# A change to a kernel

A Trainium2 kernel in raw Bass. Each change is traced through the code before it is run; then its result is given, and at the end why.

## The inputs

From the reference program:

~~~python
kernel_name = 'mk_decoder_postln_d1_seqx_r4_f4fd8a'
~~~

The reference program's inputs, by name, type and shape:

~~~text
x: float32 [4, 512, 512]
fside_BxS2xS2_0: float32 [4, 512, 512]
ctx_1024: float32 [4, 512, 256]
L0_attn_Wqkv: float32 [512, 1536]
L0_attn_bqkv: float32 [1536]
L0_attn_Wo: float32 [512, 512]
L0_attn_bo: float32 [512]
L0_ffn_gate_w: float32 [16, 512]
L0_ffn_expert_bias: float32 [16]
L0_ffn_w1: float32 [16, 512, 352]
L0_ffn_w2: float32 [16, 352, 512]
L0_ffn_w3: float32 [16, 512, 352]
L0_ffn_sw1: float32 [512, 704]
L0_ffn_sw2: float32 [704, 512]
L0_ffn_sw3: float32 [512, 704]
~~~

## The kernel

This version passes the check below. Parts that the changes do not touch are left out, as marked.

~~~python
from contextlib import ExitStack
import concourse.bass as bass
from concourse import mybir
F32 = mybir.dt.float32
F32R = mybir.dt.float32r
BF16 = mybir.dt.bfloat16
I32 = mybir.dt.int32
U32 = mybir.dt.uint32
ALU = mybir.AluOpType
ACT = mybir.ActivationFunctionType
AX = mybir.AxisListType
P = 128
HEADS = 16
# ... lines 14 to 21 left out
TOPK = 4
NV = 5
def decoder_layer(nc, x, fside, ctxw, Wqkv, bqkv, Wo, bo, gate_w, ebias, w1, w2, w3, sw1, sw2, sw3, out):
    B, S, D = x.shape
    C = D // P
    ST = S // P
    I2 = ctxw.shape[2]
    C2 = I2 // P
    E, _, F = w1.shape
    NT = B * ST
    T = B * S
    KF = [(k * P, min(P, F - k * P)) for k in range((F + P - 1) // P)]
    SH = sw1.shape[1] // F
    SCALE = float(HD) ** -0.5
    PW = ST * S - P * ST * (ST - 1) // 2
    RT = (TOPK * T + (P - 1) * E) // P
    RT += RT % 2
    assert D == 512 and S == 512 and HEADS * HD == D and I2 == 256 and sw1.shape[1] == SH * F
    x2_d = nc.dram_tensor("x2_d", [T, D], F32).ap()
    sx_d = nc.dram_tensor("sx_d", [T + P, D], F32).ap()
    with ExitStack() as ctx:
        def sb(name, shape, dt=F32, stack=ctx):
            return stack.enter_context(nc.sbuf_tensor(name, shape, dt))
        def sem(name):
# ... lines 46 to 51 stand in the diff
        sel = sb("sel", [P, C, P])
        tri16 = sb("tri16", [P, E, E])
        tri4 = sb("tri4", [P, 4, 4])
        upper = sb("upper", [P, P])
        k128 = sb("k128", [P, E, NT])
        jrow = sb("jrow", [P, P, 1])
# ... lines 58 to 62 left out
        score = sb("score", [P, NT, E])
        rank = sb("rank", [P, NT, E])
        chosen = sb("chosen", [P, NT, E])
        cwk = sb("cwk", [P, NT, TOPK])
        UPN, DNN = C * F, len(KF) * D
        WN = 2 * UPN + DNN
        room = sb("room", [P, max(2 * WN, 4 * C * D + D)])
        assert WN <= 3 * C * D
# ... lines 71 to 75 left out
        psR = [ctx.enter_context(nc.psum_tensor(f"psR{i}", [P, 512], F32)) for i in range(NR)]
        psA = ctx.enter_context(ExitStack())
        psST = psA.enter_context(nc.psum_tensor("psST", [P, 3 * 512], F32))
# ... lines 79 to 86 left out
        s_wlast = sem("s_wlast")
# ... lines 88 to 101 left out
        s_exp = sem("s_exp")
# ... lines 103 to 114 left out
        s_x2st = sem("s_x2st")
        MERGED = 8
        def quant_steps(n, cn):
            return ([("wtr", n, c) for c in range(cn)] + [("xtr", n, c) for c in range(cn)] + [("s", n)]
                    + [("ws", n), ("wq", n), ("wb", n)] + [("wqt", n, c) for c in range(cn)]
                    + [("xs", n), ("xq", n)] + [("xqt", n, c) for c in range(cn)] + [("h", n, i) for i in range(ST)])
        def quad(j):
            return (j + 2) % 4
# ... lines 123 to 129 stand in the diff
            return (kind, *(int(n) for n in ns))
        SEQ = [step(word) for word in (
            "xt:0 xt:1 xt:2 ln1 xt:3 wtr:0:0 qk:0 v:0 wtr:0:1 wtr:0:2 wtr:0:3 xtr:0:0 xtr:0:1 xtr:0:2 xtr:0:3 s:0 qk:1 "
            "v:1 ws:0 qk:2 wq:0 qk:3 wb:0 v:2 max:0 max:1 wqt:0:0 wqt:0:1 max:2 wqt:0:2 wqt:0:3 max:3 xs:0 qk:4 rows:0 "
# ... lines 134 to 152 stand in the diff
            def __init__(self, steps, start):
                self.steps, self.start, self.where, self.holder = steps, start, {}, []
                n = [0, 0, 0, 0]
                for x in steps:
                    self.where[x] = tuple(n)
                    used = TICKS.get(x[0], 0)
# ... lines 159 to 165 left out
        class At:
            def __init__(self, p, turn):
                self.p, self.turn = p, turn
            def value(self, which, local):
                p = self.p
                if self.turn is None:
# ... lines 172 to 179 left out
            def let_go(self, eng, x, more=0):
                if x[0] in BY_ACT:
                    eng.wait_ge(s_afree, self.value(2, self.p.where[x][2] + more + 1))
                else:
                    eng.wait_ge(s_dfree, self.value(1, self.p.where[x][1] + more + 1))
            def bank(self, x, more=0):
                return psR[(self.p.where[x][0] + more) % NR][:, :]
            def take_bank(self, pe, x, more=0):
                n = self.p.where[x][0] + more
                if n >= NR:
                    self.let_go(pe, *self.p.holder[n - NR])
                elif n == 0 and self.p.start[0]:
                    pe.wait_ge(s_dfree, self.value(1, 0))
                    apart(pe)
                    pe.wait_ge(s_afree, self.value(2, 0))
                return self.bank(x, more)
        A_ONLY = [x for x in SEQ if x[0] not in B_KINDS]
# ... lines 197 to 209 stand in the diff
        def passes(eng, walk):
            walk(first_pass.steps, 0, None, At(first_pass, None))
            with eng.Fori(1, B) as i:
                walk(both_pass.steps, i, i - 1, At(both_pass, i - 1))
            walk(last_pass.steps, None, B - 1, At(last_pass, None))
# ... lines 215 to 222 left out
        xs = sb("xs", [P, ST, D])
        xq = sb("xq", [P, ST, D], BF16)
        xqT = sb("xqT", [P, C, S], BF16)
        wqT = sb("wqT", [P, C, S], BF16)
        wsc_bc = sb("wsc_bc", [P, D])
        x2T = xs
        small = sb("small", [P, 16])
        biased = sb("biased", [P, ST, E])
        gmax = sb("gmax", [P, ST, 4])
        gpair = sb("gpair", [P, ST * 16])
        gpair2 = sb("gpair2", [P, ST * 16])
        grank = sb("grank", [P, ST, 4])
        cwt = sb("cwt", [P, ST, E])
        wsum = sb("wsum", [P, ST])
        epair = xs[:, 0:2, :].rearrange("p a n -> p (a n)")
        epair2 = xs[:, 2:4, :].rearrange("p a n -> p (a n)")
# ... lines 239 to 254 left out
        xT = sa("xT", [P, C, S])
        v_s = sa("v_s", [P, ST, D])
        qhl = sa("qhl", [P, 2, 2, S], F32R)
        qst = sa("qst", [P, 2, 4, S], F32R)
        kst = sa("kst", [P, 2, 4, S], F32R)
        pT = sa("pT", [P, 4, PW])
        nm = sa("nm", [P, HEADS, ST])
        nmh = sa("nmh", [4 * ST, 2, P], F32R)
        nml = sa("nml", [4 * ST, 2, P], F32R)
        rden = sa("rden", [P, S])
        otu = sa("otu", [P, C, S])
        scr_d = nc.dram_tensor("scr_d", [2 * C, 2, P, S], F32).ap()
# ... lines 267 to 271 left out
        KOFF = [0, S, 2 * S, 2 * S - P]
        def mid(t, k):
            return t.rearrange("p a (o b) -> p a o b", o=1).to_broadcast([P, t.shape[1], k, t.shape[2]])
        def last(t, k):
            return t.rearrange("p a (b o) -> p a b o", o=1).to_broadcast([P, t.shape[1], t.shape[2], k])
        def front(t, n):
            return t.rearrange("p (o a) b -> p o a b", o=1).to_broadcast([P, n, t.shape[1], t.shape[2]])
        def as4(t, n, a, b):
            return t[:, 0:n * a * b].rearrange("p (n a b) -> p n a b", a=a, b=b)
        def bias_row(b, lo):
            return b[lo:lo + D].rearrange("(a n) -> a n", a=1).to_broadcast([P, D])
        s_w = sem("s_w")
        s_slotld = sem("s_slotld")
        sw1_v = sw1.rearrange("(c p) (s f) -> p s c f", p=P, f=F)
        sw3_v = sw3.rearrange("(c p) (s f) -> p s c f", p=P, f=F)
# ... lines 287 to 300 left out
        silg = se("silg", [P, F])
        hg = se("hg", [P, F])
# ... lines 303 to 312 left out
        FG = 2
        WK = NT * TOPK * E
        wa, wb_ = work[:, 0:WK], work[:, WK:2 * WK]
        assert 2 * WK <= 2 * ST * D
# ... lines 317 to 322 left out
        assert OWN + OHA <= ST * D and ST * D + OHB <= 2 * ST * D + ST * I2 + ST * D
# ... lines 324 to 346 left out
        w1_s, w3_s = (sb(n, [P, 2, 2, C, F], F32R, stW) for n in ("w1_s", "w3_s"))
# ... lines 348 to 354 left out
        psTX, psUA, psUB, psTH, psY0 = (
            psE.enter_context(nc.psum_tensor(n, [P, 512], F32)) for n in ("psTX", "psUA", "psUB", "psTH", "psY0"))
        psP, psQ, psY1 = psR
        psY = [psY0, psY1]
# ... lines 359 to 375 left out
        s_up = sem("s_up")
        s_sil = sem("s_sil")
# ... lines 378 to 460 left out
        def _(sp):
# ... lines 462 to 473 left out
            def shared_expert(s):
                rows = sw2[s * F:(s + 1) * F, :]
# ... lines 476 to 491 left out
            def between(n, s):
                if (n, s) == (MERGED, 0):
                    sp.wait_ge(s_x2st, 16 * B)
# ... lines 495 to 502 left out
            sp.dma_start(bo_bc[:, :], bias_row(bo, 0)).then_inc(s_wlast, 16)
            sp.dma_start(wo_s[:, :, :], Wo.rearrange("(c p) n -> p c n", p=P)).then_inc(s_wlast, 16)
            sp.dma_start(ebias_bc[:, :], ebias.rearrange("(a n) -> a n", a=1).to_broadcast([P, E])).then_inc(s_wlast, 16)
            def walk(steps, a, b, at):
# ... lines 507 to 518 left out
                for x in steps:
# ... lines 520 to 524 left out
                    elif x[0] == "qk" and x[1] % 2:
# ... lines 526 to 532 left out
                        if g >= 2:
                            sp.wait_ge(s_st, a * (2 * HEADS) + 8 * (g - 1))
# ... lines 535 to 544 left out
                    elif x == ("ready",):
                        attention_over(sp)
                        sp.wait_ge(s_x2st, 16 * (B - 1))
# ... lines 548 to 554 left out
                    elif x[0] == "ln2":
                        sp.wait_ge(s_x2, b + 1)
                        apart(sp)
                        sp.dma_start(x2_v[:, bass.ds(b, 1)], x1[:, :, :]).then_inc(s_x2st, 16)
# ... lines 559 to 566 left out
            for g in range(NT // FG):
                rows = slice(FG * g, FG * (g + 1))
                sp.dma_start(fin[:, rows, :], sx_v[:, rows]).then_inc(s_cin[g], 16)
            for g in range(NT // FG):
                rows = slice(FG * g, FG * (g + 1))
                sp.wait_ge(s_cy, FG * (g + 1))
                sp.dma_start(o_v[:, rows], fin[:, rows, :]).then_inc(s_out, 16)
            sp.wait_ge(s_out, 16 * (NT // FG))
        @block.gpsimd
        def _(pool):
            n = [0]
            def fill(t, v):
# ... lines 579 to 617 left out
            def walk(steps, a, b, at):
                for x in steps:
# ... lines 620 to 623 left out
                    elif x[0] == "scores":
                        h = x[1]
                        for m, blocks in enumerate((((0, 1),), ((S, 1), (2 * S - P, 2)))):
                            pool.wait_ge(s_exp, a * (2 * HEADS) + 2 * h + m + 1)
# ... lines 628 to 632 left out
                        if 6 <= h < 6 + ST:
                            i = h - 6
                            if i == 0:
                                if b is None:
                                    pool.wait_ge(s_wlast, 48)
# ... lines 638 to 674 left out
            for g in range(NT // FG):
                rows = slice(FG * g, FG * (g + 1))
                pool.wait_ge(s_cv, g + 1)
                pool.tensor_tensor(rs2[:, rows], ve[:, rows], halfn[:, 0:FG], ALU.pow).then_inc(s_cp, 1)
        @block.scalar
        def _(act):
            def split(e, buf, which):
                act.wait_ge(s_w, e * 64 + 64)
                apart(act)
                for n in which:
                    raw, hi, lo = parts(buf)[n]
                    act.copy(hi, raw).then_inc(s_whi, 1)
# ... lines 687 to 689 left out
            def gate(h):
                act.wait_ge(s_up, h + 1)
                act.activation(silg[:, :], psUA[:, 0:F], ACT.Silu).then_inc(s_sil, 1)
            def half(kind, n, s, par):
                if kind == "ha":
                    if is_last(n, NT) and s == SH - 1:
                        act.wait_ge(s_up, NH - 1)
                        split(SH, 0, UP)
# ... lines 698 to 703 left out
                if is_last(n, NT) and s == SH - 1:
                    act.wait_ge(s_dn, NH - 1)
                    split(SH, 0, DOWN)
            def one(j, par, facts):
                if_first(act, facts, split, UP)
# ... lines 709 to 716 left out
                if_first(act, facts, split, DOWN)
# ... lines 718 to 726 left out
            def walk(steps, a, b, at):
                for x in steps:
                    if x[0] in BY_ACT:
                        act.wait_ge(s_rfull, at.ticket(x) + 1)
                        t, c = at.bank(x), x[-1]
                        if x[0] == "xt":
                            act.copy(xT[:, c, :], t).then_inc(s_afree, 1)
                        elif x[0] in ("wqt", "xqt"):
                            act.copy((wqT if x[0] == "wqt" else xqT)[:, c, :], t.bitcast(BF16)[:, 0:S]).then_inc(s_afree, 1)
                        elif x[0] == "x2t":
                            act.copy(x2T[:, c, :], t).then_inc(s_afree, 1)
                        elif x[0] == "lg":
                            act.copy(lgT[:, :], t[0:E, :]).then_inc(s_afree, 1)
                        else:
                            act.activation(score[:, bass.ds(b * ST, ST), :].rearrange("p n e -> p (n e)"), t[:, 0:ST * E],
                                           ACT.Sigmoid).then_inc(s_afree, 1)
                    elif x[0] == "qk":
                        n = x[1]
                        m = n // 2 + C * (n % 2)
                        act.wait_ge(s_rfull, at.ticket(x) + 1)
                        if n >= 2:
                            act.wait_ge(s_scr, a * (32 * C) + 32 * (n // 2))
                        act.activation(qhl[:, n % 2, 0, :], at.bank(x), ACT.Identity,
                                       bias=bqk[:, m:m + 1]).then_inc(s_qkhi, 1)
                    elif x[0] == "scores":
                        h = x[1]
                        if h >= 4:
                            act.wait_ge(s_pv, a * (HEADS // 2) + h // 2 - 1)
                            apart(act)
                        for m, (lo, hi) in enumerate(((0, S), (S, PW))):
                            act.wait_ge(s_st, a * (2 * HEADS) + 2 * h + m + 1)
                            act.activation(pT[:, h % 4, lo:hi], psST[:, lo:hi], ACT.Exp, scale=SCALE).then_inc(s_exp, 1)
                    elif x[0] == "weigh" and x[1] % 4 == 3:
                        act.wait_ge(s_pv, a * (HEADS // 2) + x[1] // 2 + 1)
# ... lines 761 to 763 left out
                    elif x[0] == "split":
                        split(x[1], x[1], UP + DOWN)
                    elif x == ("lead",):
                        high_x(0, 0)
                    elif x[0] in ("ha", "hb"):
                        half(*x, x[1] % 2)
                    elif x[0] == "a2":
                        at.let_go(act, ("h", 0, ST - 1))
# ... lines 772 to 780 left out
        def _(pe):
            SPLIT = [(0, 0), (1, 0), (0, 1)]
            def counts():
                pe.wait_ge(s_dve, last_pass.end()[3])
                pe.wait_ge(s_afree, last_pass.end()[2])
                pe.matmul(psP[:, 0:NE], upper[:, :], chosen[:, :, :].rearrange("p n e -> p (n e)"), start=True, stop=True)
                pe.matmul(psQ[:, 0:NE], ones[:, :], chosen[:, :, :].rearrange("p n e -> p (n e)"), start=True,
# ... lines 788 to 798 left out
            def up(par, buf):
                for t, w in ((psUA, w1_s), (psUB, w3_s)):
                    for c in range(C):
                        for n, (a_, b_) in enumerate(SPLIT):
                            mm = pe.matmul(t[:, 0:F], xgT[:, par, a_, c * P:(c + 1) * P], w[:, buf, b_, c, :],
# ... lines 804 to 824 left out
            def half(kind, n, s, par):
                if kind == "ha":
                    if s == 0:
                        pe.wait_ge(s_xe, n + 1)
                    if n == 0:
                        pe.wait_ge(s_wlo, 2 * (s + 1))
                    if not (is_first(n) and s == 0):
                        pe.wait_ge(s_hm, SH * n + s)
                    up(par, s)
                    return
# ... lines 835 to 840 stand in the diff
                elif not is_first(n):
                    down_shared(n - 1, SH - 1, 1 - par)
                turned(SH * n + s)
            def between(n, s):
                if (n, s) == (MERGED, 1):
                    counts()
                for m in FILLS.get((n, 0) if s else (n - 1, 1), []):
# ... lines 848 to 857 left out
            def down_routed(j, par, regs):
                pe.wait_ge(s_ht, j + (NH + 1))
                pe.wait_ge(s_ye, NT if is_first(j) else j + (NT - 1))
                apart(pe)
                pe.wait_ge(s_w2lo, regs[0])
                down(psY[par], bass.ds(regs[1], 1))
            def one(j, par, state):
# ... lines 865 to 868 left out
                if not is_last(j, RT):
                    gathered(j + 1, 1 - par)
                if is_first(j):
                    down_shared(NT - 1, SH - 1, 1 - par)
                after = registers(j + 1) if j + 1 < RT else None
                if not is_first(j):
# ... lines 875 to 880 stand in the diff
                return mm
            pe.wait_ge(s_const, 15)
            pe.wait_ge(s_wfirst, 32)
            for c in range(C):
                mm = pe.transpose(psOT[:, c * E:(c + 1) * E], gw[:, c * P:(c + 1) * P], ident[0:E, 0:E])
            mm.then_inc(s_gw, 1)
            pe.wait_ge(s_gwT, 3)
            def walk(steps, a, b, at):
# ... lines 889 to 892 left out
                group = {}
                for x in steps:
                    if x == ("ready",):
                        pe.wait_ge(s_zero, 1)
                    elif x == ("lead",):
                        loaded(0)
# ... lines 899 to 904 stand in the diff
                    if b is None and x in (("qk", 0), ("v", 0), ("wo", 0)):
                        pe.wait_ge(*{"qk": (s_wqk, 32), "v": (s_wv, 32), "wo": (s_wlast, 48)}[kind])
                    if x == ("xt", 0):
                        pe.wait_ge(s_x, 16 * (a + 1))
                    elif x in (("qk", 0), ("h", 0, 0), ("h", 1, 0), ("wo", 0), ("lg",), ("lgt",)):
                        at.let_go(pe, {"qk": ("xt", C - 1), "h": ("xqt", n, (C2 if n else C) - 1), "wo": ("bc", C - 1),
                                       "lg": ("x2t", C - 1), "lgt": ("lg",)}[kind])
                        apart(pe)
                    elif x == ("wtr", 0, 0):
                        pe.wait_ge(s_bw, 32 * b + 32)
                    elif kind == "xtr" and c == 0:
                        pe.wait_ge(s_qin, 2 * b + n + 1)
                    elif kind in ("ws", "wb"):
                        pe.wait_ge(s_diag, 4 * b + 2 * n + 1 + (kind == "wb"))
                    elif kind in ("wqt", "xqt") and c == 0:
                        pe.wait_ge(s_quant, 4 * b + 2 * n + 1 + (kind == "xqt"))
                    elif x == ("x2t", 0):
# ... lines 922 to 924 left out
                    elif kind == "scores" and n % 4 == 0:
                        pe.wait_ge(s_mrow[n // 4 % 2], 32 * (2 * a + n // 8 + 1))
                    elif x == ("bc", 0):
                        pe.wait_ge(s_rden, a + 1)
                    elif kind == "rows":
                        at.let_go(pe, ("max", 4 * n + 3), ST - 1)
                        apart(pe)
                    if kind in ONE:
                        t = at.take_bank(pe, x)
                    if kind in ("rows", "lgt"):
                        apart(pe)
# ... lines 936 to 942 left out
                    elif kind == "max":
                        i, j = n // 4 % 2, n % 4
                        for q in range(ST):
                            t = at.take_bank(pe, x, q)
# ... lines 947 to 949 left out
                            pe.matmul(t[:, q * P:(q + 1) * P], identb[:, :], mask_qk[:, :], start=False,
                                      stop=True).then_inc(s_rfull, 1)
                    elif kind == "rows":
                        mm = pe.transpose(t[0:4 * ST, 0:P], nm[:, 4 * n:4 * n + 4, :].rearrange("p h q -> p (h q)"),
                                          ident[:, :])
                    elif kind == "scores":
                        i, j = n // 4 % 2, n % 4
                        for kb in (0, 3, 1, 2):
                            if n and kb in (0, 3):
                                pe.wait_ge(s_exp, a * (2 * HEADS) + 2 * n - (kb == 0))
                            o, w = (KOFF[kb], S - kb * P) if kb < 3 else (KOFF[3] - P, 2 * P)
                            mm = pe.matmul(psST[:, o:o + w], kst[0:98, i, j, kb * P:(kb + 1) * P], qst[0:98, i, j, S - w:S],
# ... lines 962 to 964 left out
                    elif kind == "weigh":
                        p_, part = divmod(n, 2)
                        g, two = divmod(p_, 2)
                        pe.wait_ge(s_sel, a * (3 * HEADS) + 6 * p_ + (6 if part else 4))
                        if n % 4 == 0 and g:
                            pe.wait_ge(s_ot, a * C + g)
                        if n == 0:
                            at.let_go(pe, ("v", ST - 1))
                        pair = [(2 * p_ + m, 2 * two + m) for m in range(2)]
                        for kb in ((1, 2, 3) if part else (0,)):
                            cols = slice(KOFF[kb], KOFF[kb] + S - kb * P)
                            for h, j in pair:
                                pe.matmul(psOT[HD * j:HD * (j + 1), kb * P:S], v_s[:, kb, h * HD:(h + 1) * HD],
                                          pT[:, h % 4, cols], start=(kb == 0), stop=(kb == ST - 1), skip_group_check=True)
                            for h, j in pair:
                                q0 = HD * quad(j)
                                mm = pe.matmul(psDEN[q0:q0 + HD, kb * P:S], hot[:, g, :], pT[:, h % 4, cols],
# ... lines 982 to 985 left out
                    elif kind == "bc":
                        mm = product(t, [(sel[:, n, :], rden[:, :])])
                    elif kind == "wo":
                        mm = product(t, [(otu[:, k, n * P:(n + 1) * P], wo_s[:, k, :]) for k in range(C)])
                    elif kind == "wtr":
                        mm = transposes(t, wc if n else wf, c)
                    elif kind == "xtr":
                        mm = transposes(t, h1 if n else x1, c)
                    elif kind in ("ws", "xs"):
                        w = I2 if n else D
                        mm = product(t[:, 0:w], [(ones[:, :], dg[:, int(kind == "xs"), 0:w])])
                    elif kind == "wb":
                        mm = product(t, [(ones[:, :], dg[:, 0, :])])
                    elif kind in ("wqt", "xqt"):
                        mm = transposes(t.bitcast(BF16)[:, 0:S], xq, c, identb)
                    elif kind == "h":
                        mm = product(t, [(xqT[:, k, c * P:(c + 1) * P], wqT[:, k, :]) for k in range(C2 if n else C)])
                    elif kind == "x2t":
                        mm = transposes(t, x1, n)
                    elif kind == "lg":
                        mm = product(t[0:E, :], [(gwT[:, k, :], x2T[:, k, :]) for k in range(C)])
                    elif kind == "lgt":
                        for i in range(ST):
                            mm = pe.transpose(t[:, i * E:(i + 1) * E], lgT[:, i * P:(i + 1) * P], ident[0:E, 0:E])
                    if kind in ONE:
# ... lines 1011 to 1015 left out
        def _(dve):
# ... lines 1017 to 1021 left out
            def split(e, buf, which):
                for n in which:
                    raw, hi, lo = parts(buf)[n]
                    dve.wait_ge(s_whi, e * 3 + (n + 1))
                    apart(dve)
                    dve.tensor_tensor(lo, raw, hi.bitcast(F32), ALU.subtract).then_inc(s_wlo if n in UP else s_w2lo, 1)
# ... lines 1028 to 1033 left out
            def places():
                cnt = offs[:, NT, :].rearrange("p (e o) -> p e o", o=1)
                pv = wa[:, 0:E * NT].rearrange("p (e k) -> p e k", e=E)
                link(dve.tensor_tensor(pv, cnt.to_broadcast([P, E, NT]), k128[:, :, :], ALU.is_gt))
# ... lines 1038 to 1040 left out
                link(dve.tensor_tensor(pe2, ntile[:, :].rearrange("p (o e) -> p o e", o=1).to_broadcast([P, E, E]),
                                       tri16[:, :, :], ALU.mult))
# ... lines 1043 to 1045 left out
                link(dve.scalar_tensor_tensor(out=pos[:, :, :], in0=base[:, :].rearrange("p (o e) -> p o e", o=1).to_broadcast([P, NT, E]),
                                              scalar=float(P), in1=pos[:, :, :], op0=ALU.mult, op1=ALU.add))
            def slots():
                isk = as4(wa, NT, TOPK, E)
                tmp = as4(wb_, NT, TOPK, E)
                link(dve.tensor_tensor(isk, mid(rank[:, :, :], TOPK), front(krow[:, :, :], NT), ALU.is_equal))
# ... lines 1052 to 1056 left out
                assert step[0] == NLOW, step[0]
                link(dve.tensor_scalar(hi_i[:, :, :], posk_i[:, :, :], 7, None, ALU.logical_shift_right))
                link(dve.tensor_copy(hi_f[:, :, :], hi_i[:, :, :]))
                link(dve.tensor_copy(vals[:, :, :, 2], cwk[:, :, :]))
                link(dve.tensor_tensor(cwr[:, :, :], cwk[:, :, :], vals[:, :, :, 2], ALU.subtract))
# ... lines 1062 to 1064 left out
            def filled(m):
                if m:
                    dve.wait_ge(s_ohb, m)
                    apart(dve)
                if m >= 2:
                    dve.wait_ge(s_ohm, m - 1)
                dve.tensor_tensor(ohJ[:, :, :], jrow[:, 0:RT, :].rearrange("p r o -> p o r").to_broadcast([P, TOPK, RT]),
                                  hi_f[:, m, :].rearrange("p (k o) -> p k o", o=1).to_broadcast([P, TOPK, RT]),
                                  ALU.is_equal).then_inc(s_ohj, 1)
                dve.wait_ge(s_ohj, m + 1)
                dve.tensor_tensor(ohB[:, m % 2],
                                  ohJ[:, :, :].rearrange("p k (o r) -> p k o r", o=1).to_broadcast([P, TOPK, NV, RT]),
                                  vals[:, m].rearrange("p k (v o) -> p k v o", o=1).to_broadcast([P, TOPK, NV, RT]),
                                  ALU.mult).then_inc(s_ohb, 1)
            def owners():
                pj = work[:, 0:RT * E].rearrange("p (j e) -> p j e", e=E)
                link(dve.tensor_tensor(pj, tend[:, :].rearrange("p (o e) -> p o e", o=1).to_broadcast([P, RT, E]),
                                       jrow[:, 0:RT, :].to_broadcast([P, RT, E]), ALU.is_le))
                link(dve.tensor_reduce(need_f[:, :], pj, AX.X, ALU.add))
            def firsts():
# ... lines 1085 to 1094 left out
                link(dve.tensor_tensor(run_f[:, 0:NG], jrow[:, GSTART:RT:GROUP, 0], tend[:, E - 1:E].to_broadcast([P, NG]),
# ... lines 1096 to 1116 left out
            def between(n, s):
                stage = {(MERGED, 1): totals, (MERGED + 1, 0): places, (MERGED + 1, 1): slots, (NT - 2, 1): owners,
                         (NT - 1, 0): firsts, (NT - 1, 1): sources}.get((n, s))
                for m in FILLS.get((n, s), []):
# ... lines 1121 to 1127 left out
            def gated(h):
                dve.wait_ge(s_sil, h + 1)
                dve.tensor_tensor(hg[:, :], silg[:, :], psUB[:, 0:F], ALU.mult).then_inc(s_hm, 1)
            def weighted(j):
                dve.wait_ge(s_sil, j + NH + 1)
                dve.scalar_tensor_tensor(out=hg[:, :], in0=silg[:, :], scalar=cws[:, j:j + 1], in1=psUB[:, 0:F],
# ... lines 1134 to 1145 left out
            def half(kind, n, s, par):
                if kind == "ha":
                    if is_last(n, NT) and s == SH - 1:
                        split(SH, 0, UP)
# ... lines 1150 to 1156 left out
                if is_last(n, NT) and s == SH - 1:
                    split(SH, 0, DOWN)
            def one(j, par, facts):
                if_first(dve, facts, split, UP)
# ... lines 1161 to 1167 left out
                if_first(dve, facts, split, DOWN)
# ... lines 1169 to 1175 left out
            def walk(steps, a, b, at):
# ... lines 1177 to 1182 left out
                def after():
                    dve.wait_ge(s_dve, at.ordered(x) + k[0])
# ... lines 1185 to 1189 left out
                def normalise(r, signal):
# ... lines 1191 to 1193 left out
                    apart(dve)
# ... lines 1195 to 1205 left out
                def scaled(dst, src, t, m, sc, rc):
                    w = dst.shape[2]
                    done(dve.tensor_tensor(dst, src, t[:, 0:w].rearrange("p (a n) -> p a n", a=1).to_broadcast([P, ST, w]),
                                           ALU.mult))
                    dve.wait_ge(s_dfree, at.freed(x) + 1)
# ... lines 1211 to 1216 left out
                    for i in range(ST):
                        made(dve.tensor_scalar(v[:, i, :], v[:, i, :], rc[:, i:i + 1], QMAX, ALU.mult, ALU.min))
                    after()
                    made(dve.tensor_scalar(v, v, -QMAX, ROUND, ALU.max, ALU.add))
                    after()
                    dve.tensor_scalar(q, v, -ROUND, None, ALU.add).then_inc(s_quant, 1)
# ... lines 1223 to 1246 stand in the diff
                    link(dve.reciprocal(wsum[:, :], wsum[:, :]))
                    link(dve.tensor_tensor(cwt[:, :, :], cwt[:, :, :],
                                           wsum[:, :].rearrange("p (n o) -> p n o", o=1).to_broadcast([P, ST, E]), ALU.mult))
                    link(dve.tensor_tensor(as4(epair, ST, TOPK, E), mid(rank_, TOPK), front(krow[:, :, :], ST), ALU.is_equal))
                    link(dve.tensor_tensor(as4(epair, ST, TOPK, E), as4(epair, ST, TOPK, E), mid(cwt[:, :, :], TOPK), ALU.mult))
                    link(dve.tensor_reduce(cwk_, as4(epair, ST, TOPK, E), AX.X, ALU.add))
                for x in steps:
# ... lines 1254 to 1256 left out
                    w, cn = (I2, C2) if n else (D, C)
# ... lines 1258 to 1260 left out
                    elif kind == "split":
                        split(n, n, UP + DOWN)
                    elif kind == "lead":
                        low_x(0, 0)
                    elif kind in ("ha", "hb"):
                        half(*x, x[1] % 2)
                    if kind in BY_ACT or kind in ("ready", "split", "lead", "ha", "hb"):
                        continue
                    if kind in ONE:
                        dve.wait_ge(s_rfull, at.ticket(x) + 1)
                        t = at.bank(x)
# ... lines 1272 to 1276 left out
                    elif kind == "v":
                        if b is None and n == 0:
                            dve.wait_ge(s_wv, 32)
                        done(dve.tensor_tensor(v_s[:, n, :], t, bv_bc[:, :], ALU.add))
                    elif kind == "max":
                        for q in range(ST):
                            dve.wait_ge(s_rfull, at.ticket(x) + (q + 1))
                            done(dve.tensor_reduce(nm[:, n, q:q + 1], at.bank(x, q)[:, 0:(q + 1) * P], AX.X, ALU.max,
                                                   negate=True))
                    elif kind == "rows":
# ... lines 1287 to 1290 left out
                    elif kind == "weigh" and n == HEADS - 1:
                        dve.wait_ge(s_pv, a * (HEADS // 2) + HEADS // 2)
                        dve.reciprocal(rden[:, :], psDEN[:, :]).then_inc(s_rden, 1)
                    elif kind == "bc":
                        dve.wait_ge(s_ot, a * C + C)
                        done(dve.tensor_tensor(otu[:, n, :], otu[:, n, :], t, ALU.mult))
                    elif kind == "wo":
                        dve.wait_ge(s_xrb, ST * (a + 1))
                        done(dve.tensor_tensor(xr[:, n, :], xr[:, n, :], t, ALU.add))
                    elif kind == "ln1":
                        dve.wait_ge(s_dfree, at.freed(x))
                        normalise(xr, s_qin)
                    elif kind in ("wtr", "xtr"):
                        am = amw if kind == "wtr" else amx
                        done(dve.tensor_reduce(am[:, c:c + 1], t, AX.X, ALU.max, apply_absolute_value=True))
                    elif kind == "s":
                        dve.wait_ge(s_dfree, at.freed(x))
# ... lines 1308 to 1325 left out
                    elif kind == "ws":
                        made(scaled(xs[:, :, 0:w], wc[:, :, :] if n else wf[:, :, :], t, amw, wsc, rws))
# ... lines 1328 to 1333 left out
                    elif kind == "wq":
                        dve.wait_ge(s_dve, at.ordered(x))
                        quantised(xs[:, :, 0:w], xq[:, :, 0:w], rws)
                    elif kind == "wb":
                        done(dve.tensor_copy(wsc_bc[:, :], t))
                    elif kind == "xs":
                        made(scaled(xs[:, :, 0:w], gate_half if n else x1[:, :, :], t, amx, xsc, rxs))
                    elif kind == "xq":
                        dve.wait_ge(s_dve, at.ordered(x))
                        apart(dve)
                        dve.wait_ge(s_rfull, at.ticket(("wqt", n, cn - 1)) + 1)
                        apart(dve)
                        quantised(xs[:, :, 0:w], xq[:, :, 0:w], rxs)
# ... lines 1347 to 1349 left out
                    elif kind == "a2":
                        dve.wait_ge(s_silu, b + 1)
                        dve.tensor_tensor(gate_half, gate_half, h1[:, :, I2:D], ALU.mult).then_inc(s_qin, 1)
                        dve.wait_ge(s_qin, 2 * b + 2)
                    elif kind == "ln2":
                        dve.wait_ge(s_dfree, at.freed(x))
                        made(dve.tensor_tensor(h1[:, :, :], h1[:, :, :], x1[:, :, :], ALU.add))
                        after()
# ... lines 1358 to 1370 stand in the diff
            shared(dve, half, between)
            tiles(dve, one, tile_facts(dve, 0))
            cc = [0]
            def counted(ins):
                ins.then_inc(s_cc, 1)
                cc[0] += 1
            def centred(g):
                rows = slice(FG * g, FG * (g + 1))
                dve.wait_ge(s_cp, g + 1)
                dve.scalar_tensor_tensor(out=nb[:, rows], in0=mv2[:, rows, 0], scalar=-1.0, in1=rs2[:, rows],
                                         op0=ALU.mult, op1=ALU.mult).then_inc(s_cn, 1)
            for g in range(NT // FG):
                rows = slice(FG * g, FG * (g + 1))
# ... lines 1384 to 1390 left out
                dve.tensor_scalar(ve[:, rows], mv2[:, rows, 1], LN_EPS, None, ALU.add).then_inc(s_cv, 1)
# ... lines 1392 to 1397 left out
def kernel(**inputs):
# ... lines 1399 to 1408 left out
    for i, (shape, dtype) in enumerate(_OUTS):
        dt = _mybir.dt.from_np(_np.dtype(dtype))
        args.append(nc.dram_tensor(f"out_{i}_dram", shape, dt, kind="ExternalOutput").ap())
    decoder_layer(nc, *args)
    r = _run(nc, [arrays], core_ids=[0])
    got = tuple(r.results[0][f"out_{i}_dram"] for i in range(len(_OUTS)))
    return got[0]
~~~

## The check

Each version is built for the chip and then run in the instruction-level simulator with its race detector on. The run must end, and the outputs must be finite and agree with the reference within bounds. A version can fail by a data race, a semaphore race, a deadlock, NaN or inf, wrong values, a read of memory that it has not written, or a refusal by the build. The simulator fills memory that was never written with NaN and refuses most reads of bytes that still belong to an earlier tile.

## Change 1, to the kernel above

~~~diff
--- before.py
+++ after.py
@@ -46,6 +46,7 @@
             return ctx.enter_context(nc.semaphore(name))
         ident = sb("ident", [P, P])
         identb = sb("identb", [P, P], BF16)
+        twice = identb[:, :].rearrange("p (o n) -> p o n", o=1).to_broadcast([P, 2, P])
         ones = sb("ones", [P, P])
         mask_qk = sb("mask_qk", [P, P], BF16)
         hot = sb("hot", [P, 4, 32])
@@ -123,7 +124,7 @@
         def merge(*lists):
             return [x for items in lists for x in items]
         b_steps = [("ln1",)] + quant_steps(0, C) + [("a2",)] + quant_steps(1, C2) + [("ln2",)] + [
-            ("x2t", c) for c in range(C)] + [("lg",), ("lgt",), ("route",)]
+            ("x2t", c) for c in range(C)] + [("lg",), ("lgt",)] + [("route", i) for i in range(4)]
         B_KINDS = {x[0] for x in b_steps}
         def step(word):
             kind, *ns = word.split(":")
@@ -134,19 +135,18 @@
             "xq:0 qk:5 v:3 scores:0 xqt:0:0 xqt:0:1 max:4 xqt:0:2 scores:1 max:5 xqt:0:3 scores:2 max:6 h:0:0 h:0:1 "
             "h:0:2 h:0:3 weigh:0 max:7 a2 wtr:1:0 weigh:1 wtr:1:1 xtr:1:0 xtr:1:1 scores:3 s:1 rows:1 qk:6 weigh:2 "
             "ws:1 wq:1 qk:7 scores:4 wb:1 weigh:3 wqt:1:0 max:8 scores:5 max:9 wqt:1:1 xs:1 scores:6 weigh:4 scores:7 "
-            "max:10 max:11 weigh:5 xq:1 weigh:6 rows:2 weigh:7 max:12 xqt:1:0 max:13 scores:8 max:14 xqt:1:1 scores:9 "
+            "max:10 max:11 weigh:5 xq:1 weigh:6 rows:2 weigh:7 fill:2 fill:3 max:12 xqt:1:0 max:13 scores:8 max:14 xqt:1:1 scores:9 "
             "max:15 h:1:0 scores:10 rows:3 h:1:1 h:1:2 weigh:8 h:1:3 scores:11 weigh:9 ln2 scores:12 weigh:10 "
             "scores:13 weigh:11 scores:14 weigh:12 weigh:13 scores:15 x2t:0 x2t:1 x2t:2 weigh:14 x2t:3 weigh:15 lg "
-            "bc:0 bc:1 lgt bc:2 bc:3 route wo:0 wo:1 wo:2 wo:3 ").split()]
+            "bc:0 bc:1 lgt bc:2 bc:3 route:0 route:1 route:2 route:3 fill:0 fill:1 wo:0 wo:1 wo:2 wo:3 ").split()]
         assert [x for x in SEQ if x[0] in B_KINDS] == b_steps
         assert len(set(SEQ)) == len(SEQ)
         ONE = {"xt", "qk", "v", "rows", "bc", "wo", "wtr", "xtr", "ws", "wb", "wqt", "xs", "xqt", "h", "x2t", "lg", "lgt"}
         TICKS = {"max": ST, **dict.fromkeys(ONE, 1)}
-        CHAIN = {"rows": 1, "ln1": 11, "ln2": 12, "s": None, "ws": ST + 2, "wq": ST + 1, "xs": 3, "xq": ST + 1,
-                 "route": 24}
+        CHAIN = {"rows": 1, "ln1": 11, "ln2": 12, "s": None, "ws": ST + 2, "wq": ST + 1, "xs": 3, "xq": ST + 1}
         BY_ACT = {"xt", "wqt", "xqt", "x2t", "lg", "lgt"}
         def chain(x):
-            return {0: 3 + 2 * C, 1: 3 + 2 * C2}[x[1]] if x[0] == "s" else CHAIN.get(x[0], 0)
+            return {0: 3 + 2 * C, 1: 3 + 2 * C2}[x[1]] if x[0] == "s" else ((8, 5, 3, 8)[x[1]] if x[0] == "route" else CHAIN.get(x[0], 0))
         def apart(eng):
             eng.sem_inc(s_apart, 1)
         class Pass:
@@ -197,13 +197,15 @@
         first_pass = Pass(A_ONLY, (0, 0, 0, 0))
         both_pass = Pass(SEQ, first_pass.end())
         ending = [("ready",)] + [step(word) for word in (
-            "split:0 lead ln1 ha:0:0 wtr:0:0 wtr:0:1 wtr:0:2 hb:0:0 wtr:0:3 xtr:0:0 split:1 xtr:0:1 xtr:0:2 xtr:0:3 "
-            "s:0 ha:0:1 hb:0:1 ws:0 ha:1:0 wq:0 hb:1:0 wb:0 ha:1:1 wqt:0:0 wqt:0:1 hb:1:1 wqt:0:2 wqt:0:3 xs:0 ha:2:0 "
-            "xq:0 hb:2:0 ha:2:1 xqt:0:0 xqt:0:1 xqt:0:2 xqt:0:3 hb:2:1 h:0:0 h:0:1 h:0:2 h:0:3 a2 wtr:1:0 ha:3:0 "
-            "wtr:1:1 xtr:1:0 xtr:1:1 hb:3:0 s:1 ha:3:1 hb:3:1 ws:1 ha:4:0 wq:1 hb:4:0 ha:4:1 wb:1 wqt:1:0 hb:4:1 "
-            "wqt:1:1 xs:1 ha:5:0 xq:1 hb:5:0 ha:5:1 xqt:1:0 xqt:1:1 hb:5:1 h:1:0 h:1:1 h:1:2 ha:6:0 h:1:3 ln2 hb:6:0 "
-            "ha:6:1 x2t:0 hb:6:1 x2t:1 ha:7:0 x2t:2 x2t:3 hb:7:0 lg ha:7:1 lgt route hb:7:1 ").split()]
-        assert [x for x in ending if x[0] in B_KINDS] == b_steps
+            "split:0 wtr:0:0 wtr:0:1 wtr:0:2 fill:0 fill:1 lead ln1 fill:2 fill:3 fill:4 ha:0:0 hb:0:0 wtr:0:3 xtr:0:0 "
+            "split:1 xtr:0:1 xtr:0:2 xtr:0:3 s:0 fill:5 fill:6 ha:0:1 hb:0:1 ws:0 ha:1:0 wq:0 hb:1:0 wb:0 ha:1:1 "
+            "wqt:0:0 wqt:0:1 hb:1:1 wqt:0:2 wqt:0:3 xs:0 ha:2:0 xq:0 hb:2:0 ha:2:1 xqt:0:0 xqt:0:1 xqt:0:2 xqt:0:3 "
+            "hb:2:1 h:0:0 h:0:1 h:0:2 h:0:3 a2 wtr:1:0 ha:3:0 wtr:1:1 xtr:1:0 xtr:1:1 hb:3:0 s:1 ha:3:1 hb:3:1 ws:1 "
+            "ha:4:0 wq:1 hb:4:0 ha:4:1 wb:1 wqt:1:0 hb:4:1 wqt:1:1 xs:1 ha:5:0 xq:1 hb:5:0 ha:5:1 xqt:1:0 xqt:1:1 "
+            "hb:5:1 h:1:0 h:1:1 h:1:2 ha:6:0 h:1:3 ln2 hb:6:0 ha:6:1 fill:7 fill:8 fill:9 x2t:0 x2t:1 x2t:2 x2t:3 "
+            "fill:10 lg hb:6:1 lgt ha:7:0 route:0 hb:7:0 route:1 ha:7:1 route:2 hb:7:1 route:3 ").split()]
+        assert [x for x in ending if x[0] in B_KINDS and x[0] not in ("ln1", "wtr")] == [
+            x for x in b_steps if x[0] not in ("ln1", "wtr")]
         assert [x for x in ending if x[0] in ("ha", "hb")] == [
             (half_, n, s) for n in range(MERGED) for s in range(SH) for half_ in ("ha", "hb")]
         last_pass = Pass(ending, both_pass.end(B - 1))
@@ -835,6 +837,7 @@
                 if s == SH - 1 and not is_last(n, NT):
                     loaded(n + 1)
                 if s == SH - 1 and is_last(n, NT):
+                    clocked(psY1[:, 0:2 * P], 20)
                     gathered(0, 0)
                 if s:
                     down_shared(n, s - 1, par)
@@ -875,6 +878,9 @@
                     down_routed(j - 1, 1 - par, before)
                 turned(j + NH)
                 return regs, after
+            def clocked(t, n):
+                for i in range(n):
+                    pe.matmul(t.rearrange("p (o n) -> p o n", o=2), identb[:, :], twice, start=True, stop=True)
             def product(out_, pairs):
                 for n, (l, r) in enumerate(pairs):
                     mm = pe.matmul(out_, l, r, start=(n == 0), stop=(n == len(pairs) - 1))
@@ -899,6 +905,19 @@
                     elif x[0] in ("ha", "hb"):
                         half(*x, x[1] % 2)
                     if x[0] in ("ready", "lead", "ha", "hb", "split"):
+                        continue
+                    if x[0] == "fill":
+                        later = steps[steps.index(x) + 1:]
+                        if a is None and ("ha", 0, 0) in later:
+                            clocked(psUA[:, 0:2 * P], 4)
+                        elif a is None:
+                            clocked(at.take_bank(pe, next(y for y in later if y[0] in ONE))[:, 0:2 * P], 4)
+                        else:
+                            h = next((y[1] for y in later if y[0] == "scores"), HEADS)
+                            if h or b is not None:
+                                pe.wait_ge(s_exp, a * (2 * HEADS) + max(2 * h - 1, 0))
+                                apart(pe)
+                            clocked(psST[:, 0:2 * P], 4)
                         continue
                     kind, n = x[0], (x[1] if len(x) > 1 else None)
                     c = x[2] if len(x) > 2 else None
@@ -1223,24 +1242,28 @@
                 def link(ins):
                     made(ins)
                     after()
-                def ranks(out_, val, tri, m, t1, t2):
+                def earlier_equal(val, tri, m, t1):
                     link(dve.tensor_tensor(as4(t1, ST, m, m), mid(val, m), last(val, m), ALU.is_equal))
                     link(dve.tensor_tensor(as4(t1, ST, m, m), as4(t1, ST, m, m), front(tri, ST), ALU.mult))
+                def ranks(out_, val, m, t1, t2):
                     link(dve.tensor_tensor(as4(t2, ST, m, m), mid(val, m), last(val, m), ALU.is_gt))
                     link(dve.tensor_tensor(as4(t1, ST, m, m), as4(t1, ST, m, m), as4(t2, ST, m, m), ALU.add))
                     link(dve.tensor_reduce(out_, as4(t1, ST, m, m), AX.X, ALU.add))
-                def route(score_, rank_, chosen_, cwk_):
+                grouped = biased[:, :, :].rearrange("p n (g r) -> p (n g) r", g=4)
+                def best_groups(score_):
                     link(dve.tensor_tensor(biased[:, :, :], score_,
                                            ebias_bc[:, :].rearrange("p (o e) -> p o e", o=1).to_broadcast([P, ST, E]), ALU.add))
-                    grouped = biased[:, :, :].rearrange("p n (g r) -> p (n g) r", g=4)
                     link(dve.tensor_reduce(gmax[:, :, :].rearrange("p n g -> p (n g)"), grouped, AX.X, ALU.max))
-                    ranks(grank[:, :, :], gmax[:, :, :], tri4[:, :, :], 4, gpair, gpair2)
+                    earlier_equal(gmax[:, :, :], tri4[:, :, :], 4, gpair)
+                    ranks(grank[:, :, :], gmax[:, :, :], 4, gpair, gpair2)
                     link(dve.tensor_scalar(grank[:, :, :], grank[:, :, :], 2.0, None, ALU.is_lt))
+                def only_these():
                     spread = grank[:, :, :].rearrange("p n (g o) -> p (n g) o", o=1).to_broadcast([P, ST * 4, 4])
                     link(dve.tensor_tensor(grouped, grouped, spread, ALU.mult))
                     link(dve.tensor_scalar(grank[:, :, :], grank[:, :, :], BIG, -BIG, ALU.mult, ALU.add))
                     link(dve.tensor_tensor(grouped, grouped, spread, ALU.add))
-                    ranks(rank_, biased[:, :, :], tri16[:, :, :], E, epair, epair2)
+                    earlier_equal(biased[:, :, :], tri16[:, :, :], E, epair)
+                def weights_of(score_, rank_, chosen_, cwk_):
                     link(dve.tensor_scalar(chosen_, rank_, float(TOPK), None, ALU.is_lt))
                     link(dve.tensor_tensor(cwt[:, :, :], chosen_, score_, ALU.mult))
                     link(dve.tensor_reduce(wsum[:, :], cwt[:, :, :], AX.X, ALU.add))
@@ -1358,13 +1381,20 @@
                         asked[0] = 3
                         normalise(h1, s_x2)
                     elif kind == "route":
-                        at.let_go(dve, ("lgt",))
-                        apart(dve)
-                        dve.wait_ge(s_x2st, 16 * b + 16)
-                        apart(dve)
                         rows = bass.ds(b * ST, ST)
-                        dve.wait_ge(s_wlast, 48)
-                        route(score[:, rows, :], rank[:, rows, :], chosen[:, rows, :], cwk[:, rows, :])
+                        if n == 0:
+                            at.let_go(dve, ("lgt",))
+                            apart(dve)
+                            dve.wait_ge(s_x2st, 16 * b + 16)
+                            apart(dve)
+                            dve.wait_ge(s_wlast, 48)
+                            best_groups(score[:, rows, :])
+                        elif n == 1:
+                            only_these()
+                        elif n == 2:
+                            ranks(rank[:, rows, :], biased[:, :, :], E, epair, epair2)
+                        else:
+                            weights_of(score[:, rows, :], rank[:, rows, :], chosen[:, rows, :], cwk[:, rows, :])
                     want = chain(x)
                     assert k[0] == want, (x, k[0], want)
             passes(dve, walk)
~~~

### Trace

1. The hunks in order.
 - `twice`: a [P,2,P] step-0 view of `identb`.
 - `b_steps`: `route` becomes four steps.
 - `SEQ`: gains `fill:2 fill:3` after `weigh:7` and `fill:0 fill:1` before `wo:0`; `CHAIN`/`chain` give route 8, 5, 3, 8.
 - `ending`: reordered, with fills 0 to 10; its assertion now ignores `ln1` and `wtr`.
 - PE `half`: `clocked(psY1[:, 0:2 * P], 20)` at the last shared half.
 - New `clocked`, and a `fill` branch in the PE walk writing psUA, a psR bank, or psST columns 0:256, with an `s_exp` wait.
 - DVE: `ranks` loses its first two links to `earlier_equal`; `route` splits into `best_groups`, `only_these`, `ranks`, `weights_of`.

2. Chain counts against `assert k[0] == want`.
 - `best_groups`: add, reduce, 2 (`earlier_equal`), 3 (`ranks`), `is_lt` = 8.
 - `only_these`: mult, tensor_scalar, add, 2 = 5.
 - `ranks`: 3.
 - `weights_of`: is_lt, mult, reduce, reciprocal, mult, is_equal, mult, reduce = 8.
 - The total of 24 equals the old constant, so `last_pass.end()[3]` in `counts` still covers the whole route. The operations keep their old order.

3. Can data be lost between route steps? Each `link` ends in `after()`, a wait on `s_dve`, so every step ends with its last write complete. epair holds the result of route:1 until route:2. epair aliases xs and x2T; lg on PE reads x2T, and route:0 still opens with `at.let_go(dve, ("lgt",))`, `s_x2st` and `s_wlast`, before any epair write. In the ending ha/hb steps lie between; the printed shared code writes hg on DVE and silg on ACT, neither of them xs, gpair or biased. The score rows come from the ACT Sigmoid of lgt, covered by the same let_go.

4. Assertions on the lists. SEQ filtered to B_KINDS ends route:0 to route:3, equal to `b_steps`; `fill` is not in B_KINDS, so A_ONLY contains the four fills as well. Labels are unique, so `steps.index(x)` is right. The ending filtered without ln1 and wtr runs xtr, s, ws, wq, wb, wqt, xs, xq, xqt, h, a2, then the second set, ln2, x2t, lg, lgt, route: equal. The ha/hb order is 0:0, 0:1, ... 7:1, unchanged.

5. Other engines meeting `fill`. The printed ACT and DVE branches match no such kind; on DVE chain gives 0 and no `made` runs. `TICKS.get` gives 0, so no bank ticket moves. Whether an omitted line names `("route",)` cannot be seen.

6. Fills in SEQ. For fill:2 the next scores is h = 8, so PE waits `s_exp >= 32a + 15`. Each head adds 2: the 15th is the m = 0 part of head 7, reading psST 0:512, bank 0. The m = 1 part reads 512:1280, banks 1 and 2. The fill writes 0:256, bank 0 only. This is the same number that scores:8 uses for kb = 0, `2 * n - 1`. For fill:0 no scores follow, h = 16, the wait is 32a + 31, the bank-0 exp of head 15. The first pass has a = 0 and the loop a = i; `h` is non-zero, so the wait is always issued. The later scores writes follow on PE, whose matmuls complete in program order.

7. Is `clocked` a legal matmul? `identb` is bf16, 128 by 128 stationary; `twice` is 256 moving columns; the output is 256 fp32, 1 KiB within one bank. `identb` already serves as lhsT in `max`, and PE waits `s_const` 15 before the walk. A step-0 free dimension on a read leaves dim 0 as the partitions. `start=True` overwrites, and real groups that follow start again.

8. Fills 0 to 4 of the ending write psUA, placed in PSUM that psA's tensors gave up. Could ACT or DVE still be reading there? For psST: weigh:15 waits `s_sel` 6p + 6, which Pool raises after `s_exp` 2h + 2, so all exps are finished. For psDEN: bc:0 waits `s_rden`. For psOT: DVE's bc waits `s_ot`, and wo lets go of bc. All of these precede `ready` on PE. The first reader of psUA is `gate(0)`, after `s_up` from the real `up`, whose groups come later on the same queue.

9. Fills 5 to 10 use `take_bank` of the next ONE step. For fill:5 that is ws:0, ticket 8; the holder is ticket 5, xtr:0:1, and `let_go` waits for DVE's release. ws:0 later repeats that wait and overwrites. For fills 7 to 9 it is x2t:0, whose holder is h:1:1. For fill:10 it is lg, whose holder is x2t:1, released by ACT. No holder lies later in the order, so no cycle arises here.

10. wtr:0:0 to 0:2 now precede ln1 and lead. Tickets 0, 1, 2: the first waits for all earlier frees on both engines. `at.freed(ln1)` follows the new order. PE waits `s_bw` for wf. Does that load depend on ln1? The load's line is omitted; nothing printed makes it wait on ln1. amw's earlier readers belong to the previous s:1 and ws:1, long finished through chain waits.

11. Moving x2t and lg ahead of hb:6:1: each engine walks the same list, so PE, ACT and DVE keep one common order. ACT copies x2t after ha:6:1, needing only PE's earlier transposes.

12. `clocked(psY1, 20)` at hb(NT-1, 1). NT is a multiple of 4, so NT-1 is odd and its par is 1: psY1 is the very bank of this tile. Is a partial sum destroyed? `down_shared(n, 0, par)` for this tile comes after the fill on PE; the previous call wrote tile NT-2 to psY0. The last content, tile NT-3, was finished at hb(NT-2, 0).

13. Has tile NT-3's reader finished? The `s_ye` wait of `down_shared` would follow the fill; its body is omitted. Printed order helps: ha(NT-1, 1) waits `s_hm >= 2(NT-1) + 1`, raised by the DVE gating of half 2(NT-1), itself after `s_sil` from ACT. The evacuation of NT-3 belongs around hb(NT-2, 0), several DVE steps earlier. The Trainium skill describes ScalarE and VectorE queues as strict FIFO, and the drain after a Vector op as no visibility fence. A read of PSUM, followed by gating ops behind their own waits, is over by then. The evacuation line itself is unseen.

14. Weighing: counts, lists, banks and waits agree. The riskiest new access is the psY1 fill, which takes no wait of its own; `pe.wait_ge(s_hm, SH * n + s)` in the preceding ha orders it. No certain fault stands, so the forecast is a pass, with a data race on psY1 as the main alternative.

Verdict before the run: it passes the check (chance of passing: 73 in 100).

### Result

The version passed the check. It also gave the right result on a Trainium2 chip.

## Why change 1 passed

A near version failed with a data race:

~~~text
PsumBankConflict: PSUM bank conflict (core 0): Activation READ(psUA) and the earlier PE WRITE(psUA) both use PSUM bank 4, partitions 0-31, and nothing orders them: the earlier instruction is PE instruction #2865 and engine Activation is only synchronized with PE instructions through #2843.
Prior Instruction I-13129 :  PE Matmult out=[dt.float32@psUA_set+352:[[512, 128], [1, 128]]] in=[dt.bfloat16@identb_set:[[128, 128], [1, 128]], dt.bfloat16@identb_set:[[128, 128], [1, 128]]] start_tensor_calc=True stop_tensor_calc=True tile_size=(128, 128) tile_position=(0, 0) 
[cut]
~~~

From that version to this one (the hunks that bear on the fault; 2 others are left out):

~~~diff
--- before.py
+++ after.py
@@ -838,5 +838,5 @@
                     loaded(n + 1)
                 if s == SH - 1 and is_last(n, NT):
-                    clocked(40)
+                    clocked(psY1[:, 0:2 * P], 20)
                     gathered(0, 0)
                 if s:
@@ -879,7 +879,7 @@
                 turned(j + NH)
                 return regs, after
-            def clocked(n):
+            def clocked(t, n):
                 for i in range(n):
-                    pe.matmul(psUA[:, F:F + P], identb[:, :], identb[:, :], start=True, stop=True)
+                    pe.matmul(t.rearrange("p (o n) -> p o n", o=2), identb[:, :], twice, start=True, stop=True)
             def product(out_, pairs):
                 for n, (l, r) in enumerate(pairs):
@@ -908,10 +908,15 @@
                         continue
                     if x[0] == "fill":
-                        if a is None:
-                            clocked(8)
+                        later = steps[steps.index(x) + 1:]
+                        if a is None and ("ha", 0, 0) in later:
+                            clocked(psUA[:, 0:2 * P], 4)
+                        elif a is None:
+                            clocked(at.take_bank(pe, next(y for y in later if y[0] in ONE))[:, 0:2 * P], 4)
                         else:
-                            for i in range(4):
-                                pe.matmul(psST[:, PW:PW + S // 2].rearrange("p (o n) -> p o n", o=2), identb[:, :], keep,
-                                          start=True, stop=True)
+                            h = next((y[1] for y in later if y[0] == "scores"), HEADS)
+                            if h or b is not None:
+                                pe.wait_ge(s_exp, a * (2 * HEADS) + max(2 * h - 1, 0))
+                                apart(pe)
+                            clocked(psST[:, 0:2 * P], 4)
                         continue
                     kind, n = x[0], (x[1] if len(x) > 1 else None)
~~~

The fragile point is a filler matmul that lands in a bank another engine still reads. Skill-page rule (PSUM): accesses by two engines to one bank and quadrant must be ordered, even at disjoint columns.

The near version's `clocked` always wrote `psUA[:, F:F + P]`. The message's offset 352 shows F = 352, so columns 352 to 479 share the bank of `psUA[:, 0:F]`, which `gate` reads on Activation after `s_up`. That wait reached only PE #2843; the filler was #2865. The message does not name the step; it is likely a call after an `up`: fill:5 onward, or `clocked(40)`.

Here psUA is filled only while `("ha", 0, 0) in later`. The first real `up` follows on PE, whose matmuls complete in order, so `gate(0)`'s `s_up` wait covers those fillers. Later fillers use `at.take_bank(pe, next(y for y in later if y[0] in ONE))`, whose `let_go` waits for the bank's previous reader. The call in `half` writes psY1 after `pe.wait_ge(s_hm, SH * n + s)`; the body of `down_shared`, and so which tiles use psY1 and who reads it last, is left out.

In SEQ the near version wrote psST columns 1280 to 1535, in bank 2, which Exp reads, without its own wait; no message concerns it. Here bank 0 is written after `s_exp`.

The trace in hindsight. The forecast was right. Steps 8 and 9 decided it: psUA is filled only before the first gate, and every later walk filler goes to a bank released through `let_go`. Step 6 does the same for psST; its counts 32a + 15 and 32a + 31 recount correctly, as do 8 + 5 + 3 + 8 = 24 and the holders xtr:0:1, h:1:1 and x2t:1. No printed line settles a step as false, but step 12 is unsupported: it takes psY1 for the bank of tile NT-1, while the bank that `down_shared` writes is not printed. psY1 is also psR[2], which the walk's steps take between the halves of a merged tile, and the first `down_routed`, on psY0, waits `s_ye` for all NT tiles; both suggest that shared tiles use psY0 alone. Steps 3, 5, 8, 10, 12 and 13 rested partly on left-out lines: shared code, `("route",)` uses, Pool's `s_sel`, the wf load, the body of `down_shared` and psY1's evacuation. The pass shows no fault there in this run.

To carry over. When filler matmuls are added to keep the array busy, check for each call which engine may still read that PSUM bank, not those columns, and find the wait or later completion signal that orders the filler against that read.
